# A change to a kernel

A Trainium2 kernel in Tile. Each change is traced through the code before it is run; then its result is given, and at the end why.

## The inputs

From the reference program:

~~~python
kernel_name = 'mk_macaron_d1_jaxref_r8_0da64a'
_drawn_inputs = setup_inputs
def setup_inputs(seed: int=0):
    np.random.seed(seed)
    _w = jnp.asarray
    def _L0_attn_setup():
        import jax, jax.numpy as jnp
        import numpy as np
        BATCH, SEQ, D_EMBED, N_HEADS, D_HEAD = (1, 256, 128, 16, 64)
        MASK_VAL = 10000000000.0
        key = jax.random.key(seed)
        ks = jax.random.split(key, 5)
        s = 1.0 / np.sqrt(D_EMBED).astype(np.float32)
        return {'x': jax.random.normal(ks[0], (BATCH, SEQ, D_EMBED), jnp.float32), 'W_Q': jax.random.normal(ks[1], (N_HEADS, D_HEAD, D_EMBED), jnp.float32) * s, 'W_K': jax.random.normal(ks[2], (N_HEADS, D_HEAD, D_EMBED), jnp.float32) * s, 'W_V': jax.random.normal(ks[3], (N_HEADS, D_HEAD, D_EMBED), jnp.float32) * s, 'W_O': jax.random.normal(ks[4], (N_HEADS, D_EMBED, D_HEAD), jnp.float32) * s}
    _L0_attn_in = _L0_attn_setup()
    def _L0_ffn_setup():
        import jax, jax.numpy as jnp
        import numpy as np
        NEG_INF = jnp.float32(-1000000000.0)
        def _router(x, Wr, br, top_k=2):
            logits = jnp.einsum('bsd,de->bse', x, Wr) + br
            _, top_idx = jax.lax.top_k(logits, top_k)
            num_experts = logits.shape[-1]
            mask = jnp.any(top_idx[..., None] == jnp.arange(num_experts), axis=-2)
            sparse_logits = jnp.where(mask, logits, NEG_INF)
            weights = jax.nn.softmax(sparse_logits, axis=-1)
            return (weights, top_idx, mask)
        key = jax.random.key(seed)
        ks = jax.random.split(key, 8)
        B, S, D, E, H = (4, 256, 128, 8, 512)
        sd = 1.0 / np.sqrt(D)
        sh = 1.0 / np.sqrt(H)
        x = jax.random.normal(ks[0], (B, S, D), dtype=jnp.float32)
        Wr = jax.random.normal(ks[1], (D, E), dtype=jnp.float32) * sd
        br = jnp.zeros((E,), dtype=jnp.float32)
        W1 = jax.random.normal(ks[2], (E, D, H), dtype=jnp.float32) * sd
        b1 = jnp.zeros((E, H), dtype=jnp.float32)
        W2 = jax.random.normal(ks[3], (E, H, D), dtype=jnp.float32) * sh
        b2 = jnp.zeros((E, D), dtype=jnp.float32)
        return {'x': x, 'Wr': Wr, 'br': br, 'W1': W1, 'b1': b1, 'W2': W2, 'b2': b2}
    _L0_ffn_in = _L0_ffn_setup()
    _d = {'L0_attn_x': _L0_attn_in['x'], 'L0_attn_W_Q': _L0_attn_in['W_Q'], 'L0_attn_W_K': _L0_attn_in['W_K'], 'L0_attn_W_V': _L0_attn_in['W_V'], 'L0_attn_W_O': _L0_attn_in['W_O'], 'L0_ffn_Wr': _L0_ffn_in['Wr'], 'L0_ffn_br': _L0_ffn_in['br'], 'L0_ffn_W1': _L0_ffn_in['W1'], 'L0_ffn_b1': _L0_ffn_in['b1'], 'L0_ffn_W2': _L0_ffn_in['W2'], 'L0_ffn_b2': _L0_ffn_in['b2']}
    _x0 = _d['L0_attn_x']
    _d['L0_attn_x'] = jax.random.normal(jax.random.fold_in(jax.random.key(seed), 1), (8, 512, 128), dtype=_x0.dtype)
    del _x0
    return _d
def setup_inputs(seed=0):
    import zlib
    import numpy as np
    out = dict(_drawn_inputs(seed))
    spreads = {'L0_ffn_br': (0.0, 0.1), 'L0_ffn_b1': (0.0, 0.1), 'L0_ffn_b2': (0.0, 0.1)}
    factors = {}
    for name, (base, spread) in spreads.items():
        noise = np.random.default_rng([zlib.crc32(name.encode()), seed]).standard_normal(out[name].shape)
        drawn = base * np.exp(spread * noise) if base else spread * noise
        out[name] = jnp.asarray(drawn.astype(out[name].dtype))
    for name, factor in factors.items():
        out[name] = (out[name] * factor).astype(out[name].dtype)
    return out
~~~

## The kernel

This version passes the check below. Parts that the changes do not touch are left out, as marked.

~~~python
from contextlib import ExitStack, nullcontext
import concourse.bass as bass
import concourse.tile as tile
from concourse import bass_isa, mybir
from concourse._compat import with_exitstack
F32 = mybir.dt.float32
F16 = mybir.dt.float16
BF = mybir.dt.bfloat16
I32 = mybir.dt.int32
AF = mybir.ActivationFunctionType
ALU = mybir.AluOpType
AX = mybir.AxisListType
PSUM = bass.MemoryType.PSUM
DRAM = bass.MemoryType.DRAM
NB, SEQ, D = 8, 512, 128
NH, DH = 16, 64
NE, HID = 8, 512
TS = SEQ // 128
WCOLS = 4 * HID
EPS = 1e-5
NEG = -1e9
PSC = 2.0 ** 14
PAIRS = ((0, 0), (1, 0), (0, 1))
FIRST, LAST = 0, NB - 1
FFN1 = [[1, 2], [3, 4, 5, 6, 7]]
FFN2 = [[0, 1, 2], [3, 4], [5, 6]]
ROOM = {"a": [[1, 2], [0, 1, 2], [5, 6]], "b": [[3, 4, 5, 6, 7], [3, 4]]}
AHEAD = 4
def drain(steps):
    for _ in steps:
        pass
class Kernel:
    def __init__(self, ctx, tc, a):
        self.ctx, self.tc, self.nc, self.a = ctx, tc, tc.nc, a
        self.groups = 0
        self.wdma = []
        self.pool_gate = None
    def pool(self, name, bufs, **kw):
        return self.ctx.enter_context(self.tc.tile_pool(name=name, bufs=bufs, **kw))
    def constants(self):
        nc = self.nc
        c = self.pool("const", 1)
        self.c = c
        self.zero = c.tile([128, 2 * D], F16, name="zero")
        nc.vector.memset(self.zero, 0.0)
        maskf = c.tile([128, 128], F32, name="maskf")
# ... lines 47 to 51 left out
        self.mask = c.tile([128, 512], BF, name="mask")
        nc.vector.memset(self.mask, 0.0)
        nc.vector.tensor_copy(self.mask[:, 384:], maskf)
        low = c.tile([128, 128], F32, name="low")
# ... lines 56 to 60 left out
        self.lowb = c.tile([128, 128], BF, name="lowb")
        nc.vector.tensor_copy(self.lowb, low)
        self.onesb = c.tile([128, 128], BF, name="onesb")
        nc.vector.memset(self.onesb, 1.0)
        self.center = c.tile([128, 128], F32, name="center")
        nc.gpsimd.memset(self.center, -1.0 / D)
        nc.gpsimd.affine_select(
            out=self.center, in_=self.center, pattern=[[-1, 128]], compare_op=ALU.not_equal,
            fill=1.0 - 1.0 / D, base=0, channel_multiplier=1,
        )
        self.onesp = c.tile([1, 128], F32, name="onesp")
        nc.vector.memset(self.onesp, 1.0 / D)
        self.r8 = c.tile([128, NE], F32, name="r8")
        for e in range(NE):
            nc.vector.memset(self.r8[:, e : e + 1], float(NE - e))
        self.tri = c.tile([128, NE, NE], F32, name="tri")
        nc.vector.memset(self.tri, 0.0)
        self.tri128 = c.tile([128, NE, NE], F32, name="tri128")
# ... lines 79 to 83 left out
        ji = c.tile([24, 64], I32, name="ji")
        nc.gpsimd.iota(ji, pattern=[[1, 64]], base=0, channel_multiplier=0)
        self.jf = c.tile([24, 64], F32, name="jf")
        nc.vector.tensor_copy(self.jf, ji)
        pi = c.tile([24, 1], I32, name="pi")
        nc.gpsimd.iota(pi, pattern=[[0, 1]], base=0, channel_multiplier=1)
        self.later = c.tile([24, 2], F32, name="later")
# ... lines 91 to 95 left out
        self.pf = c.tile([24, 1], F32, name="pf")
        nc.vector.tensor_copy(self.pf, pi)
        self.one_hot = c.tile([3 * NE, NE], BF, name="one_hot")
        nc.vector.tensor_scalar(self.one_hot, self.jf[:, 0:NE], self.pf, None, ALU.is_equal)
        self.pick = c.tile([3 * NE, NE], BF, name="pick")
        nc.vector.tensor_scalar(
            self.pick, self.jf[:, 0:NE], self.pf, 1.0 / D, ALU.is_equal, ALU.mult
        )
    def warm_up(self):
        ps = self.mtile([128, 2 * D], "ps_0")
        for _ in range(20):
            self.nc.tensor.matmul(ps, lhsT=self.zero[:, 0:D], rhs=self.zero, start=True, stop=True)
    def pools(self):
        self.small = self.pool("small", 4)
        self.mid = self.pool("mid", 2)
        self.xp = self.pool("x", 5)
        self.rowp = self.pool("rows", 7)
        self.pm = self.pool("pm", 2, space=PSUM)
        self.psS = self.pool("psS", 2, space=PSUM)
        self.psH = self.pool("psH", 1, space=PSUM)
        self.psZ = self.pool("psZ", 2, space=PSUM)
        self.pyf = self.pool("pyf", 1, space=PSUM)
# ... lines 118 to 122 left out
        self.by = self.pool("by", 2)
# ... lines 124 to 126 left out
        self.x2d = self.dram.tile([NB, 128, TS, D], F32, name="x2d")
        self.A = self.c.tile([128, 2, NH, D], F16, name="A")
        self.wv = self.c.tile([128, 2, NH * DH], F16, name="wvs")
        self.wo = self.c.tile([128, 2, 8, D], F16, name="wos")
        self.room = {
            k: self.dram.tile([max(8 * len(p) + NE - 1 for p in v) * 128, 2 * D], F16, name="xs" + k)
            for k, v in ROOM.items()
        }
    def mtile(self, shape, name):
        return self.pm.tile(shape, F32, name=name, tag="m")
    def rtile(self, shape, name):
        if self.wide:
            return self.mtile(shape, name)
        return self.psH.tile(shape, F32, name=name, tag="h")
    def all_max(self, cols, name):
        ar = self.c.tile([128, cols.shape[1]], F32, name=name + "ar")
        self.nc.gpsimd.partition_all_reduce(ar, cols, 128, bass_isa.ReduceOp.max)
        return ar
    def powers(self, m, p, r):
        nc = self.nc
        nc.vector.tensor_scalar(m, m, 2.0 ** -100, None, ALU.max)
        nc.vector.tensor_scalar(
            p.bitcast(I32), m.bitcast(I32), 0x7F800000, None, ALU.bitwise_and
        )
        nc.vector.reciprocal(r, p)
    def split(self, hi, lo, w, scale):
        nc = self.nc
        nc.scalar.activation(hi, w, AF.Copy, scale=scale)
        nc.vector.scalar_tensor_tensor(lo, w, scale, hi, ALU.mult, ALU.subtract)
    def load_x(self, b, again=False):
        t = self.xp.tile([128, TS, D], F32, name="x")
        src = self.x2d[b] if again else self.a["x"][b].rearrange("(t p) d -> p t d", p=128)
        self.nc.sync.dma_start(out=t, in_=src)
        self.x[b] = t
    def load_weights(self, st):
        nc, a = self.nc, self.a
        w = {}
        w["wr"] = st.tile([128, NE], F32, name="wr")
        w["br"] = st.tile([1, NE], F32, name="br")
        w["b1"] = st.tile([3 * NE, HID], F32, name="b1")
        w["b2"] = st.tile([3 * NE, D], F32, name="b2")
        nc.sync.dma_start(out=w["wr"], in_=a["Wr"])
        nc.sync.dma_start(out=w["br"], in_=a["br"])
        nc.sync.dma_start(out=w["b1"], in_=a["b1"].unsqueeze(0).to_broadcast([3, NE, HID]))
        nc.sync.dma_start(out=w["b2"], in_=a["b2"].unsqueeze(0).to_broadcast([3, NE, D]))
        w["w1"] = [st.tile([128, 2, HID], F32, name=f"w1{g}", tag=f"w1{g}") for g in range(4)]
        w["w2"] = [st.tile([128, 2, 4, D], F32, name=f"w2{g}") for g in range(4)]
        for g in range(4):
            e = slice(2 * g, 2 * g + 2)
            nc.sync.dma_start(out=w["w1"][g], in_=a["W1"][e].rearrange("e d h -> d e h"))
        self.load_w2(w, 0, 3)
        return w
    def load_w2(self, w, first, last):
        for g in range(first, last):
            self.nc.sync.dma_start(
                out=w["w2"][g],
                in_=self.a["W2"][2 * g : 2 * g + 2].rearrange("e (q p) d -> p e q d", p=128),
            )
    def load_more_weights(self, st, w):
        nc, a = self.nc, self.a
        self.load_w2(w, 3, 4)
        w["wq"] = st.tile([DH, NH, D], F32, name="wq")
        w["wk"] = st.tile([DH, NH, D], F32, name="wk")
        nc.sync.dma_start(out=w["wq"], in_=a["WQ"].rearrange("a h e -> h a e"))
        nc.sync.dma_start(out=w["wk"], in_=a["WK"].rearrange("a h e -> h a e"))
    def load_last_weights(self, st, w):
        nc, a = self.nc, self.a
        w["wv"] = st.tile([128, NH * DH], F32, name="wv", tag="w10")
        w["wo"] = st.tile([128, 8, D], F32, name="wo", tag="w11")
        nc.sync.dma_start(out=w["wv"], in_=a["WV"])
        nc.sync.dma_start(out=w["wo"], in_=a["WO"].rearrange("(g p) e -> p g e", p=128))
    def maximum(self, out, src):
        self.nc.vector.tensor_reduce(out, src, AX.X, ALU.max, apply_absolute_value=True)
    def thirds(self, parts, w):
        nc = self.nc
        for k in range(3):
            nc.scalar.copy(parts, w)
            if k < 2:
                nc.vector.scalar_tensor_tensor(
                    w, parts, self.later[:, k : k + 1], w, ALU.mult, ALU.add
                )
    def bound(self, out, junk, w):
        return self.nc.scalar.activation(junk, w, AF.Abs, accum_out=out).ins
    def router_weights(self, st, w):
        nc, c = self.nc, self.c
        ps = self.mtile([128, NE], "ps_wr")
        nc.tensor.matmul(ps, lhsT=self.center, rhs=w["wr"], start=True, stop=False)
        nc.tensor.matmul(ps, lhsT=self.onesp, rhs=w["br"], start=False, stop=True)
        mx = st.tile([128, 1], F32, name="mxr")
        self.maximum(mx, ps)
        p = c.tile([128, 1], F32, name="p_r")
        s = c.tile([128, 1], F32, name="s_r")
        self.powers(self.all_max(mx, "r"), p, s)
        nc.vector.tensor_scalar(s, s, 2.0 ** 5, None, ALU.mult)
        self.u_r = c.tile([128, 1], F32, name="u_r")
        nc.vector.tensor_scalar(self.u_r, p, 2.0 ** -7, None, ALU.mult)
        self.wr = c.tile([128, 2, NE], F16, name="wrs")
        self.split(self.wr[:, 0, :], self.wr[:, 1, :], ps, s)
    def ffn_weights(self, st, w):
        nc, c = self.nc, self.c
        self.wd = self.dram.tile([NE, 128, WCOLS], F16, name="wd")
        mx = st.tile([128, 9], F32, name="mx")
        nc.vector.memset(mx[:, 4:5], 0.0)
        self.maximum(mx[0:NE, 4:5], w["b1"][0:NE])
        nc.vector.tensor_scalar(mx[0:NE, 4:5], mx[0:NE, 4:5], 1.0 / D, None, ALU.mult)
        b1 = st.tile([3 * NE, HID], BF, name="b1s")
        self.thirds(b1, w["b1"])
        self.b2 = c.tile([3 * NE, D], BF, name="b2s")
        b2 = st.tile([3 * NE, D], BF, name="b2p")
        self.thirds(b2, w["b2"])
        for g in range(4):
            self.maximum(mx[:, g : g + 1], w["w1"][g].rearrange("p e h -> p (e h)"))
        wst = [st.tile([128, 2, WCOLS], F16, name=f"wst{g}") for g in range(4)]
        for g in range(4):
            last_bound = self.bound(
                mx[:, 5 + g : 6 + g], wst[g][:, 0, 1024:2048],
                w["w2"][g].rearrange("p e q d -> p (e q d)"),
            )
        where = [(self.psS, "s"), (self.psS, "s"), (self.psZ, "z"), (self.psZ, "z"),
                 (self.psH, "h"), (self.pyf, "y"), (self.pm, "m"), (self.pm, "m")]
        w1c = []
        for e, (pool, tag) in enumerate(where):
            ps = pool.tile([128, HID], F32, name="ps_w1", tag=tag)
            nc.tensor.matmul(
                ps, lhsT=self.center, rhs=w["w1"][e // 2][:, e % 2, :], start=True, stop=False
            )
            nc.tensor.matmul(
                ps, lhsT=self.pick[:, e : e + 1].to_broadcast([3 * NE, 128]), rhs=b1,
                start=False, stop=True,
            )
            w1c.append(ps)
        s = c.tile([128, 2], F32, name="s_f")
        p = c.tile([128, 2], F32, name="p_f")
        for k, (cols, e) in enumerate((((0, 5), 3), ((5, 9), 12))):
            ar = self.all_max(mx[:, cols[0] : cols[1]], f"f{k}")
            m = st.tile([128, 1], F32, name=f"m{k}")
            nc.vector.tensor_reduce(m, ar, AX.X, ALU.max)
            self.powers(m, p[:, k : k + 1], s[:, k : k + 1])
            nc.vector.tensor_scalar(s[:, k : k + 1], s[:, k : k + 1], 2.0 ** e, None, ALU.mult)
            if k == 0:
                for e in range(NE):
                    we = wst[e // 2][:, e % 2]
                    with self.behind(last_bound if e >= 3 else None):
                        self.split(we[:, 0:512], we[:, 512:1024], w1c[e], s[:, 0:1])
        self.u_y = c.tile([128, 1], F32, name="u_y")
        nc.vector.tensor_scalar(
            self.u_y, p[:, 0:1], 2.0 ** -18, p[:, 1:2], ALU.mult, ALU.mult
        )
        s_y = c.tile([128, 1], F32, name="s_y")
        nc.vector.tensor_scalar(s_y, s[:, 0:1], 4.0, s[:, 1:2], ALU.mult, ALU.mult)
        nc.vector.tensor_scalar(self.b2, b2, s_y[0 : 3 * NE, :], None, ALU.mult)
        for g in range(4):
            w2e = w["w2"][g].rearrange("p e q d -> p e (q d)")
            self.split(wst[g][:, :, 1024:1536], wst[g][:, :, 1536:2048], w2e, s[:, 1:2])
            self.last_wd = nc.sync.dma_start(
                out=self.wd[2 * g : 2 * g + 2].rearrange("e p c -> p e c"), in_=wst[g]
            ).ins
        return [wst[e // 2][:, e % 2] for e in range(NE)]
    def attn_weights(self, st, w):
        nc, c = self.nc, self.c
        A = [st.tile([128, 8, D], F32, name="A32", tag=f"w1{2 + g}") for g in range(2)]
        mx = st.tile([128, 6], F32, name="mx2")
        for g in range(4):
            ps = self.mtile([128, 4, D], "ps_a")
            for j in range(4):
                h = 4 * g + j
                nc.tensor.matmul(
                    ps[:, j, :], lhsT=w["wk"][:, h, :], rhs=w["wq"][:, h, :], start=True, stop=True
                )
            nc.scalar.copy(A[g // 2][:, g % 2 * 4 : g % 2 * 4 + 4, :], ps)
        for g in range(4):
            Ag = A[g // 2][:, g % 2 * 4 : g % 2 * 4 + 4]
            self.maximum(mx[:, 2 + g : 3 + g], Ag.rearrange("p h d -> p (h d)"))
        self.maximum(mx[:, 0:1], w["wv"])
        self.maximum(mx[:, 1:2], w["wo"].rearrange("p g e -> p (g e)"))
        ar = self.all_max(mx, "a")
        nc.vector.tensor_reduce(ar[:, 2:3], ar[:, 2:6], AX.X, ALU.max)
        p = c.tile([128, 3], F32, name="p_a")
        r = c.tile([128, 3], F32, name="r_a")
        self.powers(ar[:, 0:3], p, r)
        self.rho = c.tile([128, 1], F32, name="rho")
        nc.vector.tensor_scalar(self.rho, p[:, 2:3], 2.0 ** -10, 1.0, ALU.mult, ALU.max)
        rr = c.tile([128, 1], F32, name="rr")
        nc.vector.reciprocal(rr, self.rho)
        s = c.tile([128, 3], F32, name="s_a")
        nc.vector.tensor_scalar(s[:, 0:1], r[:, 0:1], 2.0 ** 7, rr, ALU.mult, ALU.mult)
        nc.vector.tensor_scalar(s[:, 1:2], r[:, 1:2], 2.0 ** 12, None, ALU.mult)
        nc.vector.tensor_scalar(s[:, 2:3], r[:, 2:3], 2.0 ** 5, None, ALU.mult)
        self.u_a = c.tile([128, 1], F32, name="u_a")
        nc.vector.tensor_scalar(self.u_a, p[:, 2:3], 2.0 ** -8, rr, ALU.mult, ALU.mult)
        nc.vector.tensor_scalar(self.u_a, self.u_a, rr, None, ALU.mult)
        self.u_o = c.tile([128, 1], F32, name="u_o")
        nc.vector.tensor_scalar(
            self.u_o, p[:, 0:1], 2.0 ** -19, p[:, 1:2], ALU.mult, ALU.mult
        )
        self.split(self.wv[:, 0], self.wv[:, 1], w["wv"], s[:, 0:1])
        for g in range(2):
            h = slice(8 * g, 8 * g + 8)
            self.split(self.A[:, 0, h], self.A[:, 1, h], A[g], s[:, 2:3])
        self.split(self.wo[:, 0], self.wo[:, 1], w["wo"], s[:, 1:2])
    def stats(self, seqs, shift):
        nc, g = self.nc, self.nc.gpsimd
        n = TS * len(seqs)
        with self.tc.high_priority(offset=1500) if self.urgent else nullcontext():
            st = self.small.tile([128, n, 6], F32, name=f"bst{n}", bufs=3 if n == TS else 1)
            mv = self.small.tile([128, n, 2], F32, name=f"bmv{n}", bufs=3 if n == TS else 1)
# ... lines 333 to 337 left out
            v, r, t2 = (
                self.small.tile([128, n], F32, name=f"{k}{n}", bufs=3 if n == TS else 1)
# ... lines 340 to 361 left out
    def norm(self, b, st):
        nc, x, g = self.nc, self.x[b], self.nc.gpsimd
        mean, r = st[b]
        with self.tc.high_priority(offset=1500) if self.urgent else nullcontext():
            xn = self.mid.tile([128, TS, D], F32, name="xn")
# ... lines 367 to 377 left out
    def enter(self, piece, i, b, st=None):
        nc = self.nc
        xn = self.norm(b, st or self.stats([b], shift=True))
        rows = self.rowp.tile([128, TS, 2, D], F16, name="rows")
        piece["rows"].append(rows)
        nc.scalar.copy(rows[:, :, 0, :], xn)
        e = nc.vector if self.early else nc.gpsimd
        e.tensor_tensor(rows[:, :, 1, :], xn, rows[:, :, 0, :], ALU.subtract)
        xt = self.mid.tile([128, TS, 2, D], F16, name="xrt", bufs=3)
        self.last_enter = nc.sync.dma_start_transpose(
            xt.rearrange("p t l d -> p (t l) d"), rows.rearrange("p t l d -> p (t l d)")
        ).ins
        piece["xrt", i] = xt
    def logits(self, piece, i, b):
        nc, xt = self.nc, piece["xrt", i]
        ps = self.rtile([128, TS, NE], "ps_r")
        for t in range(TS):
            for k, (wl, xl) in enumerate(((0, 0), (1, 0), (0, 1))):
                nc.tensor.matmul(
                    ps[:, t, :], lhsT=xt[:, t, xl, :], rhs=self.wr[:, wl, :],
                    start=(k == 0), stop=(k == 2),
                )
        nc.vector.tensor_scalar(
            piece["logits"][:, TS * i : TS * i + TS, :], ps, self.u_r, None, ALU.mult
        )
    def open_piece(self, seqs, name):
        T = TS * len(seqs)
        nblk = 2 * T + NE - 1
        lp = self.routep
        piece = {
            "seqs": seqs, "T": T, "nblk": nblk, "rows": [], "name": name,
            "logits": lp.tile([128, T, NE], F32, name="lg" + name),
            "w": lp.tile([128, T, 2], F32, name="w" + name),
            "pos": lp.tile([128, T, 2], I32, name="pos" + name),
            "eid": lp.tile([1, nblk], I32, name="eid" + name),
            "sel": lp.tile([3 * NE, nblk], BF, name="sel" + name),
            "xs": self.room[next(k for k in ROOM if seqs in ROOM[k])][0 : nblk * 128, :],
            "ys": self.dram.tile([nblk * 128, D], F32, name="ys" + name),
        }
        piece["send"], piece["work"] = self.scatter(piece), self.blocks(piece)
        return piece
    def clear(self, k, first, last):
        r = self.room[k][first * 128 : last * 128, :].rearrange("(p r) c -> p r c", p=128)
        self.nc.sync.dma_start(
            out=r, in_=self.zero.unsqueeze(1).to_broadcast([128, last - first, 2 * D])
        )
    def behind(self, ins):
        return nullcontext() if ins is None else self.tc.issue_after(ins)
    def top_two(self, L, T):
# ... lines 427 to 429 left out
        m = [tp.tile([128, T], F32, name=f"tm{k}") for k in range(2)]
        oh = [tp.tile(shape, F32, name=f"oh{k}") for k in range(2)]
        v = tp.tile(shape, F32, name="tv")
        iv = tp.tile([128, T], F32, name="ti")
        src = L
        for k in range(2):
# ... lines 436 to 440 left out
            if k == 0:
                src = tp.tile(shape, F32, name="tl2")
                nc.vector.scalar_tensor_tensor(src, oh[0], -3e38, L, ALU.mult, ALU.add)
        return m, oh, r8
    def shares(self, m, T, out):
        nc, tp = self.nc, self.top
        mm = tp.tile([128, T], F32, name="mm")
        nc.vector.tensor_scalar(mm, m[0], NEG, None, ALU.max)
        ex = tp.tile([128, 3, T], F32, name="ex")
# ... lines 450 to 453 left out
        den = tp.tile([128, T], F32, name="tden")
# ... lines 455 to 460 left out
    def dense(self, b, piece, weights):
        nc, x = self.nc, self.x[b]
        xt = piece["xrt", 0]
        m, oh, _ = self.top_two(piece["logits"], TS)
        w2 = self.top.tile([128, TS, 2], F32, name="w2")
        self.shares(m, TS, w2)
        shape = [128, TS, NE]
        wt = self.top.tile(shape, F32, name="wts")
        for k in range(2):
            wide = w2[:, :, k : k + 1].to_broadcast(shape)
            nc.vector.tensor_tensor(oh[k], oh[k], wide, ALU.mult)
        nc.vector.tensor_tensor(wt, oh[0], oh[1], ALU.add)
        def first(n):
            e, q = divmod(n, 4)
            w = weights(e)
            pool, tag = ((self.psS, "s"), (self.psZ, "z"))[n // 2 % 2]
            hps = pool.tile([128, 512], F32, name="hps", tag=tag)
            for k, (wl, xl) in enumerate(PAIRS):
                nc.tensor.matmul(
                    hps, lhsT=w[:, wl * 512 + q * 128 : wl * 512 + q * 128 + 128],
                    rhs=xt[:, :, xl, :], start=(k == 0), stop=(k == 2),
                )
            h = self.bh.tile([128, 2, 512], F16, name="h")
            nc.scalar.activation(h[:, 0, :], hps, AF.Relu)
            nc.vector.scalar_tensor_tensor(
                h[:, 1, :], hps, 0.0, h[:, 0, :], ALU.max, ALU.subtract
            )
            return h
        count = 4 * NE
        h = {n: first(n) for n in range(2)}
        for n in range(count):
            if n + 2 < count:
                h[n + 2] = first(n + 2)
            e, q = divmod(n, 4)
            w = weights(e)
            if q == 0:
                pool, tag = ((self.pyf, "y"), (self.psH, "h"))[e % 2]
                y = pool.tile([128, TS, D], F32, name="yps", tag=tag)
                nc.tensor.matmul(
                    y, lhsT=self.one_hot[:, e : e + 1].to_broadcast([3 * NE, 128]),
                    rhs=self.b2.unsqueeze(1).to_broadcast([3 * NE, TS, D]),
                    start=True, stop=False,
                )
            for t in range(TS):
                for k, (wl, hl) in enumerate(PAIRS):
                    c = 1024 + wl * 512 + q * 128
                    nc.tensor.matmul(
                        y[:, t, :], lhsT=h[n][:, hl, t * 128 : t * 128 + 128],
                        rhs=w[:, c : c + 128], start=False, stop=(q == 3 and k == 2 and t == TS - 1),
                    )
            del h[n]
            if q == 3:
                for t in range(TS):
                    nc.vector.scalar_tensor_tensor(
                        x[:, t, :], y[:, t, :], wt[:, t, e : e + 1], x[:, t, :],
                        ALU.mult, ALU.add,
                    )
            yield
    def dispatch(self, piece):
        nc, tc = self.nc, self.tc
        T, nblk, L = piece["T"], piece["nblk"], piece["logits"]
        tp = self.top
        shape = [128, T, NE]
        m, oh, r8 = self.top_two(L, T)
        M = tp.tile([128, T + 1, NE], BF, name="tM")
        nc.vector.tensor_tensor(M[:, 0:T, :], oh[0], oh[1], ALU.add)
        nc.vector.memset(M[:, T, :], 0.0)
        yield
        ps = self.rtile([128, T + 1, NE], "ps_k")
        nc.tensor.matmul(ps, lhsT=self.lowb, rhs=M, start=True, stop=False)
        for t in range(T):
            nc.tensor.matmul(
                ps[:, t + 1 :, :], lhsT=self.onesb,
                rhs=M[:, t, :].unsqueeze(1).to_broadcast([128, T - t, NE]),
                start=False, stop=(t == T - 1),
            )
        nb = tp.tile([128, NE], F32, name="nbk")
        nc.vector.tensor_scalar(nb, ps[:, T, :], 1.0 / 128, 63.5 / 128, ALU.mult, ALU.add)
        nc.vector.tensor_scalar(nb, nb, 2.0 ** 23, -(2.0 ** 23), ALU.add, ALU.add)
        tt = tp.tile([128, NE, NE], F32, name="ttri")
        wide = nb.unsqueeze(1).to_broadcast([128, NE, NE])
        nc.vector.tensor_tensor(tt, self.tri128, wide, ALU.mult)
        base = tp.tile([128, NE], F32, name="base")
        nc.vector.tensor_reduce(base, tt, AX.X, ALU.add)
        v = tp.tile(shape, F32, name="tv")
        R = tp.tile(shape, F32, name="tl2")
        nc.vector.tensor_tensor(R, ps[:, 0:T, :], base.unsqueeze(1).to_broadcast(shape), ALU.add)
        pf = tp.tile([128, T, 2], F32, name="pf")
        for k in range(2):
            nc.vector.tensor_tensor(v, oh[k], R, ALU.mult)
            nc.vector.tensor_reduce(pf[:, :, k], v, AX.X, ALU.add)
        nc.vector.tensor_copy(piece["pos"], pf)
        ti = tp.tile([128, NE, NE], F32, name="ttri2")
        nc.vector.tensor_tensor(ti, self.tri, wide, ALU.mult)
        incl = tp.tile([128, NE], F32, name="incl")
        nc.vector.tensor_reduce(incl, ti, AX.X, ALU.add)
        K = 3 * NE
        ge = tp.tile([K, nblk, NE], BF, name="ge")
        nc.vector.tensor_tensor(
            ge, self.jf[:, 0:nblk].unsqueeze(2).to_broadcast([K, nblk, NE]),
            incl[0:K, :].unsqueeze(1).to_broadcast([K, nblk, NE]), ALU.is_ge,
        )
        ef = tp.tile([K, nblk], F32, name="ef")
        nc.vector.tensor_reduce(ef, ge, AX.X, ALU.add)
        nc.vector.tensor_scalar(ef, ef, NE - 1.0, None, ALU.min)
        nc.vector.tensor_copy(piece["eid"], ef[0:1, :])
        nc.vector.tensor_scalar(piece["sel"], ef, self.pf, None, ALU.is_equal)
        self.shares(m, T, piece["w"])
    def scatter(self, piece):
# ... lines 570 to 587 left out
    def fetch(self, piece, j):
# ... lines 589 to 592 left out
        if j % 4 == 0:
            n = min(4, nblk - j)
            xt = self.bx.tile([128, 2, 512], F16, name="xt")
# ... lines 596 to 605 left out
        wt = self.bw.tile([128, WCOLS], F16, name="wt")
        ins = nc.sync.dma_start(
            out=wt, in_=self.wd[bass.ds(e, 1)].rearrange("o p c -> (o p) c")
        )
        self.wdma.append(ins.ins)
        piece["wt", j] = wt
    def hidden(self, piece, j):
# ... lines 613 to 616 left out
        hps = (self.psS if self.wide else self.psH).tile(
# ... lines 618 to 627 left out
        h = self.bh.tile([128, 2, 512], F16, name="h")
# ... lines 629 to 633 left out
    def blocks(self, piece):
# ... lines 635 to 641 left out
        for j in range(nblk):
# ... lines 643 to 645 left out
            if j % 4 == 0:
                yps = self.pyf.tile([128, 4, D], F32, name="yps", tag="y")
# ... lines 648 to 659 left out
            if j % 4 == 3 or j == nblk - 1:
                n, g = j % 4 + 1, j - j % 4
                yo = self.by.tile([128, 4, D], F32, name="yo")
# ... lines 663 to 670 left out
    def combine(self, piece, i, b, t):
        nc, x = self.nc, self.x[b]
        drain(piece["work"])
        g = self.gp.tile([128, 2, D], F32, name="g")
# ... lines 675 to 691 left out
    def finish(self, piece, i, b):
        with self.behind(self.wdma[-1]):
            self.load_x(b, again=True)
        for t in range(TS):
            with self.behind(self.pool_gate):
                self.combine(piece, i, b, t)
            yield
        self.nc.sync.dma_start(
            out=self.a["out"][b].rearrange("(t p) d -> p t d", p=128), in_=self.x[b]
        )
    def attn_pools(self):
        self.ap = self.pool("attn", 2)
        self.vp = self.pool("vp", 2)
        self.zp1 = self.pool("zp1", 1)
        self.yp = self.pool("yp", 4)
        self.pp = self.pool("pp", 3)
        self.hp = self.pool("hp", 2)
        self.tp = self.pool("tp", 3)
    def attn_in(self, b):
        nc = self.nc
        xn = self.norm(b, self.stats([b], shift=False))
        rows = self.mid.tile([128, 2, TS, D], F16, name="arow")
        nc.scalar.copy(rows[:, 0], xn)
        e = nc.vector if self.early else nc.gpsimd
        last = e.tensor_tensor(rows[:, 1], xn, rows[:, 0], ALU.subtract)
        xt = self.ap.tile([128, 2, SEQ], F16, name="axt")
        nc.sync.dma_start_transpose(
            xt.rearrange("p l (t d) -> p (l t) d", d=128), rows.rearrange("p l t d -> p (l t d)")
        )
        return {"b": b, "xt": xt, "last": last.ins}
    def values(self, s, half, t):
        nc, xt = self.nc, s["xt"]
        if t == 0:
            V = self.vp.tile([128, TS, 2, 8, DH + 1], F16, name="V")
# ... lines 726 to 728 left out
        V = s["V", half]
        ps = self.mtile([128, 512], "ps_v")
# ... lines 731 to 736 left out
        ps = ps.rearrange("p (h d) -> p h d", d=DH)
        nc.scalar.copy(V[:, t, 0, :, 0:DH], ps)
        nc.vector.tensor_tensor(V[:, t, 1, :, 0:DH], ps, V[:, t, 0, :, 0:DH], ALU.subtract)
    def project(self, s, h):
        nc, xt = self.nc, s["xt"]
        ps = self.mtile([128, 512], "ps_y")
        for k, (al, xl) in enumerate(PAIRS):
            nc.tensor.matmul(
                ps, lhsT=self.A[:, al, h, :], rhs=xt[:, xl, :], start=(k == 0), stop=(k == 2)
            )
        y = self.yp.tile([128, 2, 512], F16, name="yT")
        self.split(y[:, 0, :], y[:, 1, :], ps, self.u_a)
        s["y", h] = y
    def scores(self, s, hp, n):
        nc, xt = self.nc, s["xt"]
        if n == 0:
            for h in (2 * hp, 2 * hp + 1):
                s["P", h] = self.pp.tile([128, 1280], F32, name="P32")
# ... lines 755 to 758 left out
        ps = self.psS.tile([128, 512], F32, name="ps_s", tag="s")
# ... lines 760 to 767 left out
        for hd, i, off in bank:
            w = 128 * (i + 1)
            o = 64 * i * (i + 1)
            P = s["P", 2 * hp + hd][:, o : o + w]
            nm = self.small.tile([128, 1], F32, name="nm", bufs=8)
# ... lines 773 to 777 left out
    def split_p(self, s, h):
        nc, P = self.nc, s["P", h]
        hl = self.hp.tile([128, 2, 1280], F16, name="Phl")
        nc.scalar.activation(hl[:, 0, :], P, AF.Copy, scale=PSC)
        nc.vector.scalar_tensor_tensor(
            hl[:, 1, :], P, PSC, hl[:, 0, :], ALU.mult, ALU.subtract
        )
        pt = self.tp.tile([128, 2, 10, 128], F16, name="PT")
        nc.sync.dma_start_transpose(
            pt.rearrange("p l g c -> p (l g) c"), hl.rearrange("p l c -> p (l c)")
        )
        s["PT", h] = pt
    def mix(self, s, h):
        nc = self.nc
        PT = s.pop(("PT", h))
        half, j = divmod(h, 8)
        V = s["V", half]
        zp = self.psZ.tile([128, TS, DH + 1], F32, name="zp", tag="z")
# ... lines 796 to 804 left out
        R = self.small.tile([128, TS], F32, name="R")
        nc.vector.reciprocal(R, zp[:, :, DH])
        if j % 2 == 0:
            s["zn"] = self.mid.tile([128, TS, 2, DH], F32, name="zn")
# ... lines 809 to 812 left out
        if j == 0:
            s["zt"] = self.zp1.tile([128, TS, 2, 512], F16, name="zt")
        zt = s["zt"]
        if j % 2 == 1:
            zf = zn.rearrange("p t h d -> p t (h d)")
            c = j // 2 * 128
            zh = zt[:, :, 0, c : c + 128]
            nc.scalar.copy(zh, zf)
            nc.gpsimd.tensor_tensor(zt[:, :, 1, c : c + 128], zf, zh, ALU.subtract)
        if j == 7:
            z = self.ap.tile([128, TS, 8, 128], F16, name="zT")
            for g in range(2):
                nc.sync.dma_start_transpose(
                    z[:, 2 * g : 2 * g + 2].rearrange("p t c d -> p (t c) d"),
                    zt[:, 2 * g : 2 * g + 2].rearrange("p t l d -> p (t l d)"),
                )
            s["zT", half] = z
    def attn_out(self, s, i):
        nc, b = self.nc, s["b"]
        ps = self.mtile([128, D], "ps_o")
        n = 0
        for half in range(2):
            for c in range(4):
                for wl, zl in PAIRS:
                    nc.tensor.matmul(
                        ps, lhsT=s["zT", half][:, i, zl * 4 + c, :],
                        rhs=self.wo[:, wl, half * 4 + c, :],
# ... lines 840 to 843 left out
        nc.vector.scalar_tensor_tensor(
            x[:, i, :], ps, self.u_o, x[:, i, :], ALU.mult, ALU.add
        )
        if i == TS - 1:
            nc.sync.dma_start(out=self.x2d[b], in_=x)
    def run(self):
        nc = self.nc
        self.early = True
        self.wide = True
        self.urgent = True
        self.constants()
        self.pools()
        p1 = [self.open_piece(s, f"a{i}") for i, s in enumerate(FFN1)]
        p2 = [self.open_piece(s, f"b{i}") for i, s in enumerate(FFN2)]
        where1 = {b: (p, i) for p in p1 for i, b in enumerate(p["seqs"])}
        where2 = {b: (p, i) for p in p2 for i, b in enumerate(p["seqs"])}
        where2[LAST] = None
        self.warm_up()
        self.load_x(FIRST)
        logits = self.routep.tile([128, TS, NE], F32, name="lg")
        ends = {"rows": [], "logits": logits}
        with self.tc.tile_pool(name="stage", bufs=1) as st:
            w = self.load_weights(st)
            self.enter(ends, 0, FIRST)
            with self.behind(self.last_norm):
                self.router_weights(st, w)
            with self.behind(self.last_enter):
                self.load_more_weights(st, w)
                for b in (1, 2, 3, 4):
                    self.load_x(b)
            with self.tc.high_priority(offset=5000), self.behind(self.last_norm):
                first = self.ffn_weights(st, w)
            with self.behind(self.last_wd):
                self.load_last_weights(st, w)
            self.logits(ends, 0, FIRST)
            with self.tc.high_priority(offset=3000):
                drain(self.dense(FIRST, ends, lambda e: first[e]))
            self.attn_weights(st, w)
            self.urgent = False
            self.early = False
            for p, k in ((p1[0], "a"), (p1[1], "b")):
                m = self.stats(p["seqs"][0:2], shift=True)
                for i, b in enumerate(p["seqs"]):
                    if i == 2:
                        for later in p["seqs"][2:]:
                            self.load_x(later)
                        m.update(self.stats(p["seqs"][2:], shift=True))
                    self.enter(p, i, b, m)
                    self.logits(p, i, b)
                with self.behind(self.last_enter):
                    self.clear(k, 0, {"a": 31, "b": 47}[k])
                drain(p["send"])
            self.urgent = True
        self.attn_pools()
        seqs = {}
        self.early = True
        seqs[0] = self.attn_in(0)
        self.pool_gate = None
        for t in range(TS):
            self.values(seqs[0], 0, t)
        for h in range(2):
            self.project(seqs[0], h)
        self.early = False
        self.wide = False
        N = NB * 8
        events, paced = [], []
        def at(t, f, *args):
            events.append((t, f, args))
        def pace(gen, units, t0, t1):
            paced.append([gen, units, t0, t1, 0])
        def tick(t):
            events.sort(key=lambda e: e[0])
            while events and events[0][0] <= t:
                _, f, args = events.pop(0)
                f(*args)
            for p in paced:
                gen, units, t0, t1, done = p
                want = min(units, int(units * (t - t0) / (t1 - t0) + 1e-6))
                while p[4] < want:
                    next(gen, None)
                    p[4] += 1
        def begin(b, t):
            if t == 0:
                load(b)
            with self.behind(self.pool_gate):
                self.combine(*where1[b], b, t)
            if t == TS - 1:
                seqs[b] = self.attn_in(b)
                self.pool_gate = seqs[b]["last"]
        def enter(p, i, b):
            with self.behind(self.pool_gate):
                self.enter(p, i, b)
        def load(b):
            with self.behind(self.wdma[-1]):
                self.load_x(b)
        def ffn(p, t0, t1):
            pace(p["work"], 2 * p["nblk"] + 1, t0, t1)
        def send(p, t, t0, t1):
            at(t, next, p["send"])
            pace(p["send"], p["T"] + 1, t0, t1)
        def done(p, t0, t1):
            n = len(p["seqs"])
            for i, b in enumerate(p["seqs"]):
                pace(self.finish(p, i, b), TS + 1, t0 + (t1 - t0) * i / n, t0 + (t1 - t0) * (i + 1) / n)
# ... lines 948 to 1007 left out
        def fetched(e):
            if e not in wts:
                wts[e] = self.bw.tile([128, WCOLS], F16, name="wt")
                with self.behind(self.wdma[-1]):
                    nc.sync.dma_start(out=wts[e], in_=self.wd[e])
            return wts[e]
# ... lines 1014 to 1016 left out
        for _ in self.dense(LAST, ends, fetched):
# ... lines 1018 to 1023 left out
@with_exitstack
def macaron(ctx: ExitStack, tc: tile.TileContext, a):
    Kernel(ctx, tc, a).run()
def kernel(**inputs):
# ... lines 1028 to 1046 left out
    a = {
        k: nc.dram_tensor(k, list(v.shape), mybir.dt.from_np(v.dtype), kind="ExternalInput").ap()
        for k, v in host.items()
    }
    a["out"] = nc.dram_tensor("out", [NB, SEQ, D], F32, kind="ExternalOutput").ap()
# ... lines 1052 to 1057 left out
~~~

## The check

Each version is built for the chip and then run in the instruction-level simulator with its race detector on. The run must end, and the outputs must be finite and agree with the reference within bounds. A version can fail by a data race, a semaphore race, a deadlock, NaN or inf, wrong values, a read of memory that it has not written, or a refusal by the build. The simulator fills memory that was never written with NaN and refuses most reads of bytes that still belong to an earlier tile. Tile gives a tile its slot at its first write; tiles of one tag take their slots in the order in which the code first writes them, while other ready work may be reordered; a deadlock over slots is found when the kernel is built.

## Change 1, to the kernel above

~~~diff
--- before.py
+++ after.py
@@ -1,4 +1,4 @@
-from contextlib import ExitStack, nullcontext
+from contextlib import ExitStack, contextmanager, nullcontext
 import concourse.bass as bass
 import concourse.tile as tile
 from concourse import bass_isa, mybir
@@ -35,6 +35,7 @@
         self.groups = 0
         self.wdma = []
         self.pool_gate = None
+        self.queued = {}
     def pool(self, name, bufs, **kw):
         return self.ctx.enter_context(self.tc.tile_pool(name=name, bufs=bufs, **kw))
     def constants(self):
@@ -174,17 +175,15 @@
         for g in range(4):
             e = slice(2 * g, 2 * g + 2)
             nc.sync.dma_start(out=w["w1"][g], in_=a["W1"][e].rearrange("e d h -> d e h"))
-        self.load_w2(w, 0, 3)
+        self.load_w2(w, 0)
         return w
-    def load_w2(self, w, first, last):
-        for g in range(first, last):
-            self.nc.sync.dma_start(
-                out=w["w2"][g],
-                in_=self.a["W2"][2 * g : 2 * g + 2].rearrange("e (q p) d -> p e q d", p=128),
-            )
+    def load_w2(self, w, g):
+        self.nc.sync.dma_start(
+            out=w["w2"][g],
+            in_=self.a["W2"][2 * g : 2 * g + 2].rearrange("e (q p) d -> p e q d", p=128),
+        )
     def load_more_weights(self, st, w):
         nc, a = self.nc, self.a
-        self.load_w2(w, 3, 4)
         w["wq"] = st.tile([DH, NH, D], F32, name="wq")
         w["wk"] = st.tile([DH, NH, D], F32, name="wk")
         nc.sync.dma_start(out=w["wq"], in_=a["WQ"].rearrange("a h e -> h a e"))
@@ -197,55 +196,59 @@
         nc.sync.dma_start(out=w["wo"], in_=a["WO"].rearrange("(g p) e -> p g e", p=128))
     def maximum(self, out, src):
         self.nc.vector.tensor_reduce(out, src, AX.X, ALU.max, apply_absolute_value=True)
-    def thirds(self, parts, w):
+    def third(self, k, parts, w):
         nc = self.nc
-        for k in range(3):
-            nc.scalar.copy(parts, w)
-            if k < 2:
-                nc.vector.scalar_tensor_tensor(
-                    w, parts, self.later[:, k : k + 1], w, ALU.mult, ALU.add
-                )
+        nc.scalar.copy(parts, w)
+        if k < 2:
+            nc.vector.scalar_tensor_tensor(
+                w, parts, self.later[:, k : k + 1], w, ALU.mult, ALU.add
+            )
     def bound(self, out, junk, w):
         return self.nc.scalar.activation(junk, w, AF.Abs, accum_out=out).ins
-    def router_weights(self, st, w):
-        nc, c = self.nc, self.c
-        ps = self.mtile([128, NE], "ps_wr")
-        nc.tensor.matmul(ps, lhsT=self.center, rhs=w["wr"], start=True, stop=False)
-        nc.tensor.matmul(ps, lhsT=self.onesp, rhs=w["br"], start=False, stop=True)
-        mx = st.tile([128, 1], F32, name="mxr")
-        self.maximum(mx, ps)
-        p = c.tile([128, 1], F32, name="p_r")
-        s = c.tile([128, 1], F32, name="s_r")
-        self.powers(self.all_max(mx, "r"), p, s)
-        nc.vector.tensor_scalar(s, s, 2.0 ** 5, None, ALU.mult)
-        self.u_r = c.tile([128, 1], F32, name="u_r")
-        nc.vector.tensor_scalar(self.u_r, p, 2.0 ** -7, None, ALU.mult)
-        self.wr = c.tile([128, 2, NE], F16, name="wrs")
-        self.split(self.wr[:, 0, :], self.wr[:, 1, :], ps, s)
-    def ffn_weights(self, st, w):
+    def scale(self, cols, name, lift, p, s):
+        nc = self.nc
+        ar = self.all_max(cols, name)
+        m = self.c.tile([128, 1], F32, name=name + "m")
+        nc.vector.tensor_reduce(m, ar, AX.X, ALU.max)
+        self.powers(m, p, s)
+        nc.vector.tensor_scalar(s, s, lift, None, ALU.mult)
+    def weights(self, st, w, ends):
         nc, c = self.nc, self.c
         self.wd = self.dram.tile([NE, 128, WCOLS], F16, name="wd")
+        wst = [st.tile([128, 2, WCOLS], F16, name=f"wst{g}") for g in range(4)]
         mx = st.tile([128, 9], F32, name="mx")
+        mxr = st.tile([128, 1], F32, name="mxr")
+        s = c.tile([128, 3], F32, name="s_f")
+        p = c.tile([128, 3], F32, name="p_f")
+        b1 = st.tile([3 * NE, HID], BF, name="b1s")
+        self.b2 = c.tile([3 * NE, D], BF, name="b2s")
+        b2 = st.tile([3 * NE, D], BF, name="b2p")
+        self.wr = c.tile([128, 2, NE], F16, name="wrs")
+        self.u_r = c.tile([128, 1], F32, name="u_r")
         nc.vector.memset(mx[:, 4:5], 0.0)
         self.maximum(mx[0:NE, 4:5], w["b1"][0:NE])
+        self.third(0, b1, w["b1"])
+        self.enter(ends, 0, FIRST)
+        for g in range(1, 4):
+            self.load_w2(w, g)
         nc.vector.tensor_scalar(mx[0:NE, 4:5], mx[0:NE, 4:5], 1.0 / D, None, ALU.mult)
-        b1 = st.tile([3 * NE, HID], BF, name="b1s")
-        self.thirds(b1, w["b1"])
-        self.b2 = c.tile([3 * NE, D], BF, name="b2s")
-        b2 = st.tile([3 * NE, D], BF, name="b2p")
-        self.thirds(b2, w["b2"])
-        for g in range(4):
+        ps_r = self.mtile([128, NE], "ps_wr")
+        nc.tensor.matmul(ps_r, lhsT=self.center, rhs=w["wr"], start=True, stop=False)
+        nc.tensor.matmul(ps_r, lhsT=self.onesp, rhs=w["br"], start=False, stop=True)
+        self.third(1, b1, w["b1"])
+        self.third(2, b1, w["b1"])
+        def w1_bound(g):
             self.maximum(mx[:, g : g + 1], w["w1"][g].rearrange("p e h -> p (e h)"))
-        wst = [st.tile([128, 2, WCOLS], F16, name=f"wst{g}") for g in range(4)]
-        for g in range(4):
-            last_bound = self.bound(
+        def w2_bound(g):
+            self.bound(
                 mx[:, 5 + g : 6 + g], wst[g][:, 0, 1024:2048],
                 w["w2"][g].rearrange("p e q d -> p (e q d)"),
             )
         where = [(self.psS, "s"), (self.psS, "s"), (self.psZ, "z"), (self.psZ, "z"),
                  (self.psH, "h"), (self.pyf, "y"), (self.pm, "m"), (self.pm, "m")]
         w1c = []
-        for e, (pool, tag) in enumerate(where):
+        def center(e):
+            pool, tag = where[e]
             ps = pool.tile([128, HID], F32, name="ps_w1", tag=tag)
             nc.tensor.matmul(
                 ps, lhsT=self.center, rhs=w["w1"][e // 2][:, e % 2, :], start=True, stop=False
@@ -255,19 +258,43 @@
                 start=False, stop=True,
             )
             w1c.append(ps)
-        s = c.tile([128, 2], F32, name="s_f")
-        p = c.tile([128, 2], F32, name="p_f")
-        for k, (cols, e) in enumerate((((0, 5), 3), ((5, 9), 12))):
-            ar = self.all_max(mx[:, cols[0] : cols[1]], f"f{k}")
-            m = st.tile([128, 1], F32, name=f"m{k}")
-            nc.vector.tensor_reduce(m, ar, AX.X, ALU.max)
-            self.powers(m, p[:, k : k + 1], s[:, k : k + 1])
-            nc.vector.tensor_scalar(s[:, k : k + 1], s[:, k : k + 1], 2.0 ** e, None, ALU.mult)
-            if k == 0:
-                for e in range(NE):
-                    we = wst[e // 2][:, e % 2]
-                    with self.behind(last_bound if e >= 3 else None):
-                        self.split(we[:, 0:512], we[:, 512:1024], w1c[e], s[:, 0:1])
+        def w1_split(e):
+            we = wst[e // 2][:, e % 2]
+            self.split(we[:, 0:512], we[:, 512:1024], w1c[e], s[:, 0:1])
+        def w2_split(e):
+            we = wst[e // 2][:, e % 2]
+            self.split(
+                we[:, 1024:1536], we[:, 1536:2048],
+                w["w2"][e // 2][:, e % 2].rearrange("p q d -> p (q d)"), s[:, 1:2],
+            )
+            if e % 2 == 1:
+                g = e // 2
+                self.last_wd = nc.sync.dma_start(
+                    out=self.wd[2 * g : 2 * g + 2].rearrange("e p c -> p e c"), in_=wst[g]
+                ).ins
+        w1_bound(0)
+        self.maximum(mxr, ps_r)
+        self.scale(mxr, "r", 2.0 ** 5, p[:, 2:3], s[:, 2:3])
+        self.split(self.wr[:, 0, :], self.wr[:, 1, :], ps_r, s[:, 2:3])
+        nc.vector.tensor_scalar(self.u_r, p[:, 2:3], 2.0 ** -7, None, ALU.mult)
+        for e in range(8):
+            center(e)
+            if e % 2 == 1 and e < 7:
+                w1_bound(e // 2 + 1)
+        for k in range(3):
+            self.third(k, b2, w["b2"])
+        self.scale(mx[:, 0:5], "f0", 2.0 ** 3, p[:, 0:1], s[:, 0:1])
+        w2_bound(0)
+        w2_bound(1)
+        self.logits(ends, 0, FIRST)
+        for e in range(3):
+            w1_split(e)
+        w2_bound(2)
+        w1_split(3)
+        w2_bound(3)
+        self.scale(mx[:, 5:9], "f1", 2.0 ** 12, p[:, 1:2], s[:, 1:2])
+        for e in range(4, 8):
+            w1_split(e)
         self.u_y = c.tile([128, 1], F32, name="u_y")
         nc.vector.tensor_scalar(
             self.u_y, p[:, 0:1], 2.0 ** -18, p[:, 1:2], ALU.mult, ALU.mult
@@ -275,13 +302,8 @@
         s_y = c.tile([128, 1], F32, name="s_y")
         nc.vector.tensor_scalar(s_y, s[:, 0:1], 4.0, s[:, 1:2], ALU.mult, ALU.mult)
         nc.vector.tensor_scalar(self.b2, b2, s_y[0 : 3 * NE, :], None, ALU.mult)
-        for g in range(4):
-            w2e = w["w2"][g].rearrange("p e q d -> p e (q d)")
-            self.split(wst[g][:, :, 1024:1536], wst[g][:, :, 1536:2048], w2e, s[:, 1:2])
-            self.last_wd = nc.sync.dma_start(
-                out=self.wd[2 * g : 2 * g + 2].rearrange("e p c -> p e c"), in_=wst[g]
-            ).ins
-        return [wst[e // 2][:, e % 2] for e in range(NE)]
+        w2_split(0)
+        return [wst[e // 2][:, e % 2] for e in range(NE)], w2_split
     def attn_weights(self, st, w):
         nc, c = self.nc, self.c
         A = [st.tile([128, 8, D], F32, name="A32", tag=f"w1{2 + g}") for g in range(2)]
@@ -516,6 +538,24 @@
                         ALU.mult, ALU.add,
                     )
             yield
+    @contextmanager
+    def in_order(self):
+        traced = self.nc.cur_bb.bb.instructions
+        last = traced[-1]
+        yield
+        assert traced is self.nc.cur_bb.bb.instructions
+        start = next(k for k in reversed(range(len(traced))) if traced[k] is last) + 1
+        for i in traced[start:]:
+            before = self.queued.get(i.engine)
+            if before is not None:
+                self.tc.add_manual_dep(
+                    i, before.name,
+                    mybir.DependencyInfo(
+                        mybir.DependencyClass.NoSync, mybir.DependencyReason.DATA
+                    ),
+                    reason="in_order",
+                )
+            self.queued[i.engine] = i
     def dispatch(self, piece):
         nc, tc = self.nc, self.tc
         T, nblk, L = piece["T"], piece["nblk"], piece["logits"]
@@ -858,26 +898,24 @@
         where1 = {b: (p, i) for p in p1 for i, b in enumerate(p["seqs"])}
         where2 = {b: (p, i) for p in p2 for i, b in enumerate(p["seqs"])}
         where2[LAST] = None
-        self.warm_up()
-        self.load_x(FIRST)
         logits = self.routep.tile([128, TS, NE], F32, name="lg")
         ends = {"rows": [], "logits": logits}
         with self.tc.tile_pool(name="stage", bufs=1) as st:
-            w = self.load_weights(st)
-            self.enter(ends, 0, FIRST)
-            with self.behind(self.last_norm):
-                self.router_weights(st, w)
-            with self.behind(self.last_enter):
+            with self.in_order():
+                self.warm_up()
+                self.load_x(FIRST)
+                w = self.load_weights(st)
+                first, w2_split = self.weights(st, w, ends)
                 self.load_more_weights(st, w)
                 for b in (1, 2, 3, 4):
                     self.load_x(b)
-            with self.tc.high_priority(offset=5000), self.behind(self.last_norm):
-                first = self.ffn_weights(st, w)
+                e = 1
+                for n, _ in enumerate(self.dense(FIRST, ends, lambda e: first[e])):
+                    if n % 2 == 0 and e < NE:
+                        w2_split(e)
+                        e += 1
             with self.behind(self.last_wd):
                 self.load_last_weights(st, w)
-            self.logits(ends, 0, FIRST)
-            with self.tc.high_priority(offset=3000):
-                drain(self.dense(FIRST, ends, lambda e: first[e]))
             self.attn_weights(st, w)
             self.urgent = False
             self.early = False
~~~

### Trace

1. The diff, hunk by hunk.
   - The import adds `contextmanager`, and `__init__` adds `self.queued = {}`.
   - `load_w2(w, g)` loads one group. `load_weights` loads group 0, and `load_more_weights` no longer loads group 3.
   - `thirds` becomes `third(k, parts, w)`.
   - `router_weights` and `ffn_weights` merge into `weights`, with a helper `scale`. `s_f` and `p_f` grow to 3 columns. `ps_wr`, eight `ps_w1` tiles (tags s, s, z, z, h, y, m, m) and the `ps_r` of `logits` now share one written sequence.
   - `w2_split(e)` works per expert and stores a pair of experts when `e` is odd.
   - `in_order` adds a NoSync edge from each traced instruction to the previous one on its engine.
   - `run` places warm-up, loads, `weights` and the first `dense` inside `in_order`. Seven `w2_split` calls are interleaved with `dense`.

2. Loads of W2. `load_weights` issues g = 0, and `for g in range(1, 4): self.load_w2(w, g)` follows `enter`. Groups 0 to 3 are each loaded once, before the first `w2_bound`. The out tile `[128, 2, 4, D]` and the source pattern are unchanged, so no group is missing.

3. `third`. For `b1` the calls are k = 0, then 1, then 2; for `b2` they come from `for k in range(3)`. The sequence is copy, update with `later[:, 0:1]`, copy, update with `later[:, 1:2]`, copy. Does the b1 maximum see an altered `w["b1"]`? `self.maximum(mx[0:NE, 4:5], w["b1"][0:NE])` is written before `third(0, ...)`, as in the earlier order. The values agree.

4. New columns. `mx[:, 0]` comes from `w1_bound(0)`, and columns 1, 2, 3 come from the calls after `center(1)`, `center(3)` and `center(5)`, where `e // 2 + 1` gives 1, 2, 3. Column 4 has its memset and maximum. Columns 5 to 8 come from `w2_bound(0..3)`, all written before `scale(mx[:, 5:9], ...)`. The router uses column 2 of `p` and `s`, with lift 2^5 and `u_r` at 2^-7, as before. Each column is written before its read.

5. Junk of `w2_bound`. It writes `wst[g][:, 0, 1024:2048]`, 1024 F16 elements, for a 2·4·128 = 1024 element source. `w2_split(2g)` overwrites that range later, after scale "f1". `w1_split` touches only columns 0 to 1023. No result is lost.

6. `w2_split` against `dense`. `w2_split(0)` runs inside `weights`. In `run`, n = 0 calls `w2_split(1)`, n = 2 calls `w2_split(2)`, and n = 12 calls `w2_split(7)`. `dense` reads columns from 1024 of expert e first at n = 4e: n = 4 for expert 1, n = 16 for expert 4, n = 28 for expert 7. All writes are traced ahead of their reads. The `wd` stores occur at e = 1, 3, 5, 7, each after both halves of the pair, and `last_wd` ends as the fourth store. This part holds.

7. Bank tags before `logits`. Tag "m" belongs to `self.pm = self.pool("pm", 2, space=PSUM)`, so it has two slots, M0 and M1. Tiles of that tag in written order:
   - `ps_0` from `warm_up` takes M0 and is released after its twentieth matmul.
   - `ps_wr` takes M1. It is released after `self.maximum(mxr, ps_r)` and the split into `self.wr`, both written before the `center` loop.
   - `ps_w1` for e = 6 takes a free slot, M0.
   - `ps_w1` for e = 7 takes M1 after the release of `ps_wr`.
   - `ps_r` of `logits` is the fifth. `self.wide = True` at the top of `run`, so `rtile` returns `self.mtile(shape, name)`, tag "m".

   Could `center(7)` block? The readers of `ps_wr` are ahead of it on Vector and Scalar and need only router data, so no.

8. What frees a slot for `ps_r`? Either `ps_w1[6]` or `ps_w1[7]` must be fully read. The only readers are in `w1_split(e)`: `self.split(we[:, 0:512], we[:, 512:1024], w1c[e], s[:, 0:1])`, that is, one Scalar activation and one Vector `scalar_tensor_tensor`. For e = 6 and 7 these come from `for e in range(4, 8): w1_split(e)`, which stands after `self.logits(ends, 0, FIRST)`.

9. Is that only a delay, with the scheduler running the splits first? `in_order` covers the whole of `weights`. The Vector instructions traced are, in order: the `tensor_scalar` of `logits` (reads `ps`, writes `piece["logits"]`), then the `scalar_tensor_tensor` of `w1_split(0)`, 1, 2, 3, the Vector steps of scale "f1", then `w1_split(4)`, 5, 6, 7. `before = self.queued.get(i.engine)` gives each one an edge to its predecessor, so the Vector half of `w1_split(6)` cannot be placed before the `tensor_scalar` of `logits`.

10. The chain closes:
    - the first matmul into `ps_r` waits for a slot of tag "m";
    - that slot waits for the Vector read of `ps_w1[6]` (or of `ps_w1[7]`, which is later still);
    - that read is ordered behind the `tensor_scalar` of `logits` on Vector;
    - that `tensor_scalar` waits for the matmuls into `ps_r`.

    Three tiles need to be live at once in two slots. In the old version `logits` was written after `ffn_weights` had traced every split, so both m tiles had readers ahead of it. Here the readers come after it.

11. Could another pool give room? Printed PSUM pools are pm 2, psS 2, psH 1, psZ 2 and pyf 1, which is 8. The PSUM page of the Trainium skill gives 8 banks per partition with a matmul output within one bank, and a `[128, 512]` F32 tile fills one. The `m` slots are fixed at two by the printed line, and all eight `ps_w1` tiles are live at that point, none split. The tile order inside tag "m" follows the code, so `ps_r` cannot take a slot ahead of `ps_w1[6]`.

12. Remaining places. Tags w10 to w13 are reused by `wv`, `wo` and `A32` after the w1 reads, outside the block. `xp` has five slots for FIRST and 1 to 4. In `dense`, tags s and z follow splits 0 to 3, which are traced earlier. The inner lines of `stats`, `norm` and `top_two` are partly left out and do not bear on the chain.

13. Weighing. The arithmetic and the coverage of the splits stand. The cycle over the two slots of tag "m" involves only printed lines, and the per-engine order makes it hold on every schedule. It would be met while the kernel is scheduled, before any value is computed. The forecast is a deadlock over slots, reported at build.

Verdict before the run: it deadlocks (chance of passing: 4 in 100).

### Result

The version deadlocked.

~~~text
DeadlockException: Deadlock detected!
Tile ps_r_383 (needed by I-384, InstMatmult from kernel.py::418) is waiting for a slot of tag 'm' of pool 'pm' (bufs=2); all of that tag's slots are held by ps_w1_362, ps_w1_365.
Tile xrt_1466 (needed by I-1467, InstDmaTransposeAnt from kernel.py::409) is waiting for a slot of tag 'xrt' (without tag= or offset=, a tile's tag is its name) of pool 'mid' (bufs=3); all of that tag's slots are held by xrt_1263, xrt_1285, xrt_316.
If the tiles on a line above must be live at the same time, raise bufs= for their tag or give some of them another tag.
  line 1090, in kernel: with tile.TileContext(nc, schedule_with_timeline_sim=True) as tc:
~~~

## Trying a fix

Steps 8 to 10 already found this fault: `ps_r_383` is their `ps_r`, and `ps_w1_362` and `ps_w1_365` hold the two slots of tag `m` as tiles 6 and 7. The `xrt` line likely follows from the stall. Writing `logits` behind the last `w1_split` closes the cycle.

~~~diff
--- before.py
+++ after.py
@@ -287,5 +287,4 @@
         w2_bound(0)
         w2_bound(1)
-        self.logits(ends, 0, FIRST)
         for e in range(3):
             w1_split(e)
@@ -296,4 +295,5 @@
         for e in range(4, 8):
             w1_split(e)
+        self.logits(ends, 0, FIRST)
         self.u_y = c.tile([128, 1], F32, name="u_y")
         nc.vector.tensor_scalar(
~~~

With the move, both readers of `ps_w1[6]` stand ahead of the `logits` readout on Scalar and Vector, so tag `m` frees a slot without needing `ps_r`. All splits still precede `dense`, whose tags s, z, y and h are then free, and `self.wr` and `u_r` are written earlier. No tile is added. The remaining risk is a second cycle or race under `in_order` in `dense` or the omitted lines, hidden until now; it seems small. Chance of passing: 85 in 100.

The patched version passed the check.

The pass confirms that the moved line breaks the cycle over tag `m` and that the rest of the change agrees with the reference; the patched version was not run on a chip. It cures the fault but gives up the placing of the router logits ahead of the W1 splits: their matmuls now wait for the split of tile 6, and their readout on Vector stands behind all eight. Writing `w1_split(6)` ahead of `logits` looks like another mend, untested. Three wordings of the try are off. The move breaks the cycle, where the try says that it closes it. `logits` reads `ps` out with `nc.vector.tensor_scalar`, so on Vector alone. Only the W1 splits and `w2_split(0)` all precede `dense`; `w2_split(1)` to `w2_split(7)` are interleaved with it.

## Why change 1 failed

The check's own rule decides it: a tile gets its slot at its first write, in code order within a tag, so a tile that releases a slot must have its last readers free to run before the waiting tile's first write. Before the change `logits` was written after `ffn_weights`, which had already traced every split, and no `in_order` edge held those splits behind its `tensor_scalar`.

On a chip. The build stops while the instructions are being ordered, so no program exists and nothing reaches a chip.

The trace in hindsight. Steps 7 to 10 decided it and hold. Step 11 holds too: "all eight `ps_w1` tiles are live at that point, none split" is right in that no tile has had both halves of its split. `logits` has no Scalar instruction of its own, so the edges do not hold the Scalar halves behind it directly; the Vector halves alone keep every tile held.

The trace did not foresee the second waiting tile, of tag `xrt`. That line went away with the first fault, which fits a consequence. The patched version's pass settles that the rest of the change builds and gives right values in the simulator, steps 5 and 6 included.

To carry over. When a change forces per-engine program order on tiles that share a tag, count the tiles of that tag that are still held at each new first write, and check that the readers which free a slot are not ordered behind an instruction that waits for the new tile. They may be written after its first write, if they, and the work whose results they need, stand ahead of every such instruction on their engines.
